# A change to a kernel

A Trainium2 kernel in raw Bass. Each change is traced through the code before it is run; then its result is given, and at the end why.

## The inputs

From the reference program:

~~~python
kernel_name = 'mk_rec_standalone_d1_rec_r8_9e02f9'
_drawn_inputs = setup_inputs
def setup_inputs(seed: int=0):
    np.random.seed(seed)
    _w = jnp.asarray
    def _rec_inputs():
        import jax
        import jax.numpy as jnp
        _rk = jax.random.key(seed)
        r_input_data = jax.random.uniform(jax.random.fold_in(_rk, 1), (512, 12500), jnp.float32, 0.0, 1)
        return r_input_data
    r_input_data = _rec_inputs()
    def _L0_rec_setup():
        import jax, jax.numpy as jnp
        import numpy as np
        B, N_DIMS, EMBED_DIM = (1024, 12500, 16)
        H1, H2 = (128, 64)
        def _xavier(key, shape):
            fan_in, fan_out = (shape[-1], shape[-2] if len(shape) > 1 else shape[-1])
            lim = jnp.sqrt(6.0 / (fan_in + fan_out)).astype(jnp.float32)
            return jax.random.uniform(key, shape, jnp.float32, -lim, lim)
        key = jax.random.key(seed)
        ks = jax.random.split(key, 9)
        input_data = jax.random.uniform(ks[0], (B, N_DIMS), jnp.float32)
        W_lin = _xavier(ks[1], (1, N_DIMS))
        b_lin = jnp.zeros((1,), jnp.float32)
        factors = _xavier(ks[2], (N_DIMS, EMBED_DIM))
        W1 = _xavier(ks[3], (H1, EMBED_DIM))
        b1 = jnp.zeros((H1,), jnp.float32)
        W2 = _xavier(ks[4], (H2, H1))
        b2 = jnp.zeros((H2,), jnp.float32)
        W3 = _xavier(ks[5], (1, H2))
        b3 = jnp.zeros((1,), jnp.float32)
        return {'input_data': input_data, 'W_lin': W_lin, 'b_lin': b_lin, 'factors': factors, 'W1': W1, 'b1': b1, 'W2': W2, 'b2': b2, 'W3': W3, 'b3': b3}
    _L0_rec_all = _L0_rec_setup()
    _L0_rec_in = {k: v for k, v in _L0_rec_all.items() if k in ('W_lin', 'b_lin', 'factors', 'W1', 'b1', 'W2', 'b2', 'W3', 'b3')}
    del _L0_rec_all
    return {'r_input_data': r_input_data, 'L0_rec_W_lin': _L0_rec_in['W_lin'], 'L0_rec_b_lin': _L0_rec_in['b_lin'], 'L0_rec_factors': _L0_rec_in['factors'], 'L0_rec_W1': _L0_rec_in['W1'], 'L0_rec_b1': _L0_rec_in['b1'], 'L0_rec_W2': _L0_rec_in['W2'], 'L0_rec_b2': _L0_rec_in['b2'], 'L0_rec_W3': _L0_rec_in['W3'], 'L0_rec_b3': _L0_rec_in['b3']}
def setup_inputs(seed=0):
    import zlib
    import numpy as np
    out = dict(_drawn_inputs(seed))
    spreads = {'L0_rec_b1': (0.0, 0.8), 'L0_rec_b2': (0.0, 2.0)}
    factors = {'L0_rec_W2': 4.205,
     'r_input_data': 3.761,
     'L0_rec_W_lin': 8.0,
     'L0_rec_factors': 4.932,
     'L0_rec_W1': 7.117}
    for name, (base, spread) in spreads.items():
        noise = np.random.default_rng([zlib.crc32(name.encode()), seed]).standard_normal(out[name].shape)
        drawn = base * np.exp(spread * noise) if base else spread * noise
        out[name] = jnp.asarray(drawn.astype(out[name].dtype))
    for name, factor in factors.items():
        out[name] = (out[name] * factor).astype(out[name].dtype)
    return out
~~~

## The kernel

This version passes the check below.

~~~python
from contextlib import ExitStack
import concourse.bass as bass
from concourse import mybir
F32 = mybir.dt.float32
BF16 = mybir.dt.bfloat16
ALU = mybir.AluOpType
ACT = mybir.ActivationFunctionType
AX_X = mybir.AxisListType.X
P = 128
B = 512
D = 12500
E = 16
H1, H2 = 128, 64
QUAD = 32
TILES = P // QUAD
HALF = B // 2
BLOCK = B // TILES
CHUNKS = -(-D // P)
LAST_ROWS = D - (CHUNKS - 1) * P
W = E + 1
SHORT = CHUNKS - 1
GROUP = 2 * TILES
RING = 4
SLOTS = 2
GROUPS = 10
HEAD = GROUPS * GROUP
TAIL = (4, 4, 2, 2, 2, 2, 1)
DIRECT = len(TAIL) - 3
TAIL_CHUNKS = sum(TAIL)
assert HEAD + TAIL_CHUNKS == SHORT
C_W1 = 0
C_W2 = C_W1 + H1
C_W3 = C_W2 + H2
C_B1 = C_W3 + 2
C_B2 = C_B1 + 1
C_BIAS = C_B2 + 1
C_LIN = C_BIAS + 1
C_FAC = C_LIN + 1
C_SQ = C_FAC + 1
C_HALF = C_SQ + 1
C_ALL = C_HALF + TILES
def build(nc, weights, x_groups, x_tail, x_short, params, out):
    with ExitStack() as ctx:
        def sb(name, shape, dt=F32):
            return ctx.enter_context(nc.sbuf_tensor(name, shape, dt))
        def psum(name, shape):
            return ctx.enter_context(nc.psum_tensor(name, shape, F32))
        def sem(name):
            return ctx.enter_context(nc.semaphore(name))
        x = sb("x", [P, RING, GROUP * B])
        sq = sb("sq", [P, SLOTS, GROUP * B])
        xt = sb("xt", [P, TAIL_CHUNKS * B])
        sqt = sb("sqt", [P, TAIL_CHUNKS * B])
        xs = sb("xs", [P, B])
        sqs_of_short = sb("sqs_of_short", [P, B])
        w = sb("w", [P, CHUNKS, W])
        fsq = sb("fsq", [P, CHUNKS, E])
        g = sb("g", [P, CHUNKS])
        par = sb("par", [P, C_ALL])
        zeros = sb("zeros", [P, B], BF16)
        warm = sb("warm", [P, 1])
        emb_sb = sb("emb_sb", [P, B])
        sqs_sb = sb("sqs_sb", [P, B])
        h1_sb = sb("h1_sb", [P, B])
        h2_sb = sb("h2_sb", [P, HALF])
        ones = sb("ones", [P, BLOCK])
        s2 = sb("s2", [P, BLOCK])
        sig = sb("sig", [P, BLOCK])
        y = sb("y", [P, BLOCK])
        emb = psum("emb", [P, B])
        sqs = psum("sqs", [P, B])
        h1 = [psum(f"h1_{q}", [P, B]) for q in range(TILES)]
        sums = psum("sums", [P, B])
        fin = psum("fin", [P, B])
        w_loaded = sem("w_loaded")
        loaded = [sem(f"loaded{r}") for r in range(RING)]
        tail_loaded = [sem(f"tail_loaded{t}") for t in range(len(TAIL))]
        par_loaded = sem("par_loaded")
        short_loaded = sem("short_loaded")
        zeros_set = sem("zeros_set")
        short_squared = sem("short_squared")
        groups_used = sem("groups_used")
        act_squared = sem("act_squared")
        dve_squared = sem("dve_squared")
        fsq_done = sem("fsq_done")
        g_done = sem("g_done")
        emb_done = sem("emb_done")
        sqs_done = sem("sqs_done")
        emb_copied = sem("emb_copied")
        sqs_copied = sem("sqs_copied")
        h1_done = sem("h1_done")
        h1_relu = [sem(f"h1_relu{q}") for q in range(TILES)]
        h2_done = sem("h2_done")
        h2_relu = sem("h2_relu")
        ones_set = sem("ones_set")
        sums_done = sem("sums_done")
        s2_done = sem("s2_done")
        fin_done = sem("fin_done")
        sig_done = sem("sig_done")
        y_done = sem("y_done")
        stored = sem("stored")
        tail = [(t, sum(TAIL[:t]), n) for t, n in enumerate(TAIL)]
        def h1_of(q):
            return h1[q][:, 0:BLOCK], h1_sb[:, q * BLOCK:(q + 1) * BLOCK]
        def h2_of(q):
            rows = slice(q % 2 * H2, (q % 2 + 1) * H2)
            bank = (emb, h1[0])[q // 2]
            return bank[rows, 0:BLOCK], h2_sb[rows, q // 2 * BLOCK:(q // 2 + 1) * BLOCK]
        b1 = par[:, C_B1:C_B1 + 1]
        def b2(q):
            return par[q % 2 * H2:(q % 2 + 1) * H2, C_B2:C_B2 + 1]
        block = ctx.enter_context(nc.Block())
        @block.sync
        def _(sp):
            sp.dma_start(w[:, :, :], weights).then_inc(w_loaded, 16)
            sp.dma_start(xs[0:LAST_ROWS, :], x_short).then_inc(short_loaded, 16)
            for k in range(GROUPS):
                if k >= RING:
                    sp.wait_ge(groups_used, k - RING + 1)
                sp.dma_start(x[:, k % RING, :], x_groups[k]).then_inc(loaded[k % RING], 16)
                if k == 0:
                    sp.dma_start(par[:, :], params).then_inc(par_loaded, 16)
            for t, c, n in tail:
                sp.dma_start(xt[:, c * B:(c + n) * B], x_tail[:, c * B:(c + n) * B]).then_inc(tail_loaded[t], 16)
            sp.wait_ge(y_done, 1)
            sp.dma_start(out.rearrange("(q b) -> q b", b=BLOCK), y[::QUAD, :]).then_inc(stored, 16)
            sp.wait_ge(stored, 16)
        @block.gpsimd
        def _(pool):
            nc.gpsimd.memset(zeros[:, :], 0.0).then_inc(zeros_set, 1)
            nc.gpsimd.memset(ones[:, :], 1.0).then_inc(ones_set, 1)
        @block.scalar
        def _(act):
            nc.scalar.activation(warm[:, :], nc.const_aps.tensor(0.0, (P, 1), F32), ACT.Sigmoid)
            act.wait_ge(short_loaded, 16)
            nc.scalar.activation(sqs_of_short[0:LAST_ROWS, :], xs[0:LAST_ROWS, :], ACT.Square).then_inc(short_squared, 1)
            for k in range(GROUPS):
                act.wait_ge(loaded[k % RING], 16 * (k // RING + 1))
                if k >= SLOTS:
                    act.wait_ge(groups_used, k - SLOTS + 1)
                nc.scalar.activation(sq[:, k % SLOTS, 0:GROUP * B // 2], x[:, k % RING, 0:GROUP * B // 2],
                                     ACT.Square).then_inc(act_squared, 1)
            for t, c, n in tail:
                act.wait_ge(tail_loaded[t], 16)
                half = slice(c * B, c * B + n * HALF)
                nc.scalar.activation(sqt[:, half], xt[:, half], ACT.Square).then_inc(act_squared, 1)
            act.wait_ge(emb_done, 1)
            for q in range(TILES):
                cols = slice(q * BLOCK, (q + 1) * BLOCK)
                nc.scalar.copy(emb_sb[:, cols], emb[:, cols]).then_inc(emb_copied, 1)
            act.wait_ge(par_loaded, 16)
            for q in range(1, TILES, 2):
                act.wait_ge(h1_done, q + 1)
                src, dst = h1_of(q)
                nc.scalar.activation(dst, src, ACT.Relu, bias=b1).then_inc(h1_relu[q], 1)
            act.wait_ge(sums_done, 1)
            nc.scalar.activation(s2[:, :], sums[:, 0:BLOCK], ACT.Square).then_inc(s2_done, 1)
            for q in range(1, TILES, 2):
                act.wait_ge(h2_done, q + 1)
                src, dst = h2_of(q)
                nc.scalar.activation(dst, src, ACT.Relu, bias=b2(q)).then_inc(h2_relu, 1)
            act.wait_ge(fin_done, 1)
            nc.scalar.activation(sig[:, :], fin[:, 0:BLOCK], ACT.Sigmoid).then_inc(sig_done, 1)
        @block.vector
        def _(dve):
            def square(dst, src, done):
                nc.vector.tensor_tensor(dst, src, src, ALU.mult).then_inc(done, 1)
            dve.wait_ge(w_loaded, 16)
            nc.vector.scalar_tensor_tensor(out=fsq[:, :, :], in0=w[:, :, 0:E], scalar=-0.5, in1=w[:, :, 0:E],
                                           op0=ALU.mult, op1=ALU.mult).then_inc(fsq_done, 1)
            dve.wait_ge(fsq_done, 1)
            nc.vector.tensor_reduce(g[:, :], fsq[:, :, :], AX_X, ALU.add).then_inc(g_done, 1)
            for k in range(GROUPS):
                dve.wait_ge(loaded[k % RING], 16 * (k // RING + 1))
                if k >= SLOTS:
                    dve.wait_ge(groups_used, k - SLOTS + 1)
                square(sq[:, k % SLOTS, GROUP * B // 2:], x[:, k % RING, GROUP * B // 2:], dve_squared)
            for t, c, n in tail:
                dve.wait_ge(tail_loaded[t], 16)
                half = slice(c * B + n * HALF, (c + n) * B)
                square(sqt[:, half], xt[:, half], dve_squared)
                if t == DIRECT:
                    dve.wait_ge(sqs_done, 1)
                    nc.vector.tensor_copy(sqs_sb[:, :], sqs[:, :]).then_inc(sqs_copied, 1)
            dve.wait_ge(par_loaded, 16)
            def relu(tiles, b, done):
                src, dst = tiles
                nc.vector.tensor_scalar(dst, src, b, 0.0, ALU.add, ALU.max).then_inc(done, 1)
            for q in range(0, TILES, 2):
                dve.wait_ge(h1_done, q + 1)
                relu(h1_of(q), b1, h1_relu[q])
            for q in range(0, TILES, 2):
                dve.wait_ge(h2_done, q + 1)
                relu(h2_of(q), b2(q), h2_relu)
            dve.wait_ge(sig_done, 1)
            nc.vector.tensor_scalar(y[:, :], sig[:, :], 5.0, 0.5, ALU.mult, ALU.add).then_inc(y_done, 1)
        @block.tensor
        def _(pe):
            def add(acc, weights, data):
                return nc.tensor.matmul(acc, weights, data, start=False, stop=True, skip_group_check=True)
            pe.wait_ge(zeros_set, 1)
            for acc in (emb, sqs):
                for q in range(TILES):
                    nc.tensor.matmul(acc[QUAD * q:QUAD * (q + 1), :], zeros[:, 0:QUAD], zeros[:, :],
                                     start=True, stop=True)
            for acc in (sums, fin):
                nc.tensor.matmul(acc[:, 0:BLOCK], zeros[:, 0:P], zeros[:, 0:BLOCK], start=True, stop=True)
            def products(acc, lhs, width, data, n):
                pieces = max(1, TILES // n)
                step = B // pieces
                for c in range(n):
                    for k in range(pieces):
                        q = QUAD * ((c * pieces + k) % TILES)
                        last = add(acc[q:q + width, k * step:(k + 1) * step], lhs(c),
                                   data[:, c * B + k * step:c * B + (k + 1) * step])
                return last
            def factors(first):
                return lambda c: w[:, first + c, :]
            def sums_of_squares(first):
                return lambda c: g[:, first + c:first + c + 1]
            pe.wait_ge(w_loaded, 16)
            pe.wait_ge(short_loaded, 16)
            add(emb[0:W, :], w[0:LAST_ROWS, SHORT, :], xs[0:LAST_ROWS, :])
            pe.wait_ge(g_done, 1)
            pe.wait_ge(short_squared, 1)
            add(sqs[0:1, :], g[0:LAST_ROWS, SHORT:SHORT + 1], sqs_of_short[0:LAST_ROWS, :])
            for k in range(GROUPS):
                pe.wait_ge(loaded[k % RING], 16 * (k // RING + 1))
                products(emb, factors(k * GROUP), W, x[:, k % RING, :], GROUP)
                pe.wait_ge(act_squared, k + 1)
                pe.wait_ge(dve_squared, k + 1)
                products(sqs, sums_of_squares(k * GROUP), 1, sq[:, k % SLOTS, :], GROUP).then_inc(groups_used, 1)
            def row_product(acc, column, data):
                for q in range(TILES):
                    last = add(acc[QUAD * q:QUAD * q + 1, 0:BLOCK], column(q), data(q))
                return last
            def par_column(c):
                return par[:, c:c + 1]
            def block_of(t):
                return lambda q: t[:, q * BLOCK:(q + 1) * BLOCK]
            def tail_products(t):
                _, c, n = tail[t]
                pe.wait_ge(tail_loaded[t], 16)
                return products(emb, factors(HEAD + c), W, xt[:, c * B:(c + n) * B], n)
            def tail_square_products(t):
                _, c, n = tail[t]
                pe.wait_ge(act_squared, GROUPS + t + 1)
                pe.wait_ge(dve_squared, GROUPS + t + 1)
                if t < DIRECT:
                    return products(sqs, sums_of_squares(HEAD + c), 1, sqt[:, c * B:(c + n) * B], n)
                for k in range(c, c + n):
                    last = row_product(fin, lambda q: g[:, HEAD + k:HEAD + k + 1],
                                       lambda q: sqt[:, k * B + q * BLOCK:k * B + (q + 1) * BLOCK])
                return last
            pe.wait_ge(par_loaded, 16)
            pe.wait_ge(ones_set, 1)
            row_product(fin, lambda q: par_column(C_BIAS), lambda q: ones[:, :])
            for t in range(DIRECT):
                tail_products(t)
                last = tail_square_products(t)
            last.then_inc(sqs_done, 1)
            for t in range(DIRECT, len(TAIL) - 2):
                tail_products(t)
                tail_square_products(t)
            pe.wait_ge(sqs_copied, 1)
            row_product(fin, lambda q: par_column(C_SQ), block_of(sqs_sb))
            tail_products(len(TAIL) - 2)
            tail_products(len(TAIL) - 1).then_inc(emb_done, 1)
            tail_square_products(len(TAIL) - 2)
            tail_square_products(len(TAIL) - 1)
            for q in range(TILES):
                pe.wait_ge(emb_copied, q + 1)
                nc.tensor.matmul(h1_of(q)[0], par[:, C_W1:C_W1 + H1], emb_sb[:, q * BLOCK:(q + 1) * BLOCK],
                                 start=True, stop=True).then_inc(h1_done, 1)
            row_product(sums, lambda q: par_column(C_FAC), block_of(emb_sb)).then_inc(sums_done, 1)
            for q in range(TILES):
                pe.wait_ge(h1_relu[q], 1)
                nc.tensor.matmul(h2_of(q)[0], par[:, C_W2:C_W2 + H2], h1_of(q)[1],
                                 start=True, stop=True).then_inc(h2_done, 1)
            row_product(fin, lambda q: par_column(C_LIN), block_of(emb_sb))
            pe.wait_ge(s2_done, 1)
            row_product(fin, lambda q: par_column(C_HALF + q), lambda q: s2[:, :])
            pe.wait_ge(h2_relu, TILES)
            row_product(fin, lambda q: par_column(C_W3 + q % 2),
                        lambda q: h2_sb[:, q // 2 * BLOCK:(q // 2 + 1) * BLOCK]).then_inc(fin_done, 1)
def kernel(r_input_data, L0_rec_W_lin, L0_rec_b_lin, L0_rec_factors, L0_rec_W1, L0_rec_b1,
           L0_rec_W2, L0_rec_b2, L0_rec_W3, L0_rec_b3):
    import numpy as np
    import concourse.bacc as bacc
    from concourse.bass_utils import run_bass_kernel_spmd
    xt = np.asarray(r_input_data).T
    x_groups = np.ascontiguousarray(
        xt[:HEAD * P].reshape(GROUPS, GROUP, P, B).transpose(0, 2, 1, 3).reshape(GROUPS, P, GROUP * B))
    x_tail = np.ascontiguousarray(
        xt[HEAD * P:SHORT * P].reshape(TAIL_CHUNKS, P, B).transpose(1, 0, 2).reshape(P, -1))
    x_short = np.ascontiguousarray(xt[SHORT * P:])
    weights = np.zeros((CHUNKS * P, W), np.float32)
    weights[:D, 0:E] = np.asarray(L0_rec_factors)
    weights[:D, E] = np.asarray(L0_rec_W_lin)[0]
    weights = np.ascontiguousarray(weights.reshape(CHUNKS, P, W).transpose(1, 0, 2))
    params = np.zeros((P, C_ALL), np.float32)
    for q in range(0, P, QUAD):
        params[q:q + E, C_W1:C_W1 + H1] = np.asarray(L0_rec_W1).T
        params[q + E, C_LIN] = 1
        params[q:q + E, C_FAC] = 1
        params[q, C_SQ] = 1
        params[q, C_HALF + q // QUAD] = 0.5
    params[:, C_W2:C_W2 + H2] = np.asarray(L0_rec_W2).T
    params[:, C_B1] = np.asarray(L0_rec_b1)
    for h in range(2):
        params[h * H2:(h + 1) * H2, C_W3 + h] = np.asarray(L0_rec_W3)[0]
        params[h * H2:(h + 1) * H2, C_B2] = np.asarray(L0_rec_b2)
    params[0, C_BIAS] = np.asarray(L0_rec_b_lin)[0]
    params[1, C_BIAS] = np.asarray(L0_rec_b3)[0]
    nc = bacc.Bacc("TRN2", target_bir_lowering=False, num_devices=1)
    arrays = {"weights": weights, "x_groups": x_groups, "x_tail": x_tail, "x_short": x_short, "params": params}
    args = [nc.dram_tensor(name, a.shape, F32, kind="ExternalInput").ap() for name, a in arrays.items()]
    args.append(nc.dram_tensor("out", (B,), F32, kind="ExternalOutput").ap())
    build(nc, *args)
    return run_bass_kernel_spmd(nc, [arrays], core_ids=[0]).results[0]["out"]
~~~

## The check

Each version is built for the chip and then run in the instruction-level simulator with its race detector on. The run must end, and the outputs must be finite and agree with the reference within bounds. A version can fail by a data race, a semaphore race, a deadlock, NaN or inf, wrong values, a read of memory that it has not written, or a refusal by the build. The simulator fills memory that was never written with NaN and refuses most reads of bytes that still belong to an earlier tile.

## Change 1, to the kernel above

~~~diff
--- before.py
+++ after.py
@@ -13,33 +13,32 @@
 H1, H2 = 128, 64
 QUAD = 32
 TILES = P // QUAD
+BLOCK = B // TILES
 HALF = B // 2
-BLOCK = B // TILES
 CHUNKS = -(-D // P)
 LAST_ROWS = D - (CHUNKS - 1) * P
 W = E + 1
-SHORT = CHUNKS - 1
-GROUP = 2 * TILES
-RING = 4
-SLOTS = 2
-GROUPS = 10
-HEAD = GROUPS * GROUP
-TAIL = (4, 4, 2, 2, 2, 2, 1)
-DIRECT = len(TAIL) - 3
-TAIL_CHUNKS = sum(TAIL)
-assert HEAD + TAIL_CHUNKS == SHORT
+GROUP = TILES
+XW = GROUP * B
+ROW = XW + GROUP * W
+RING = 3
+LAPS = 7
+LOOPED = LAPS * RING
+GROUPS = LOOPED + RING
+assert GROUPS * GROUP + 2 == CHUNKS
+ENDS = (P, LAST_ROWS)
+SQUARES = ((0, XW // 2), (XW // 2, XW))
 C_W1 = 0
 C_W2 = C_W1 + H1
 C_W3 = C_W2 + H2
-C_B1 = C_W3 + 2
-C_B2 = C_B1 + 1
-C_BIAS = C_B2 + 1
-C_LIN = C_BIAS + 1
+C_B2 = C_W3 + 2
+C_LIN = C_B2 + 1
 C_FAC = C_LIN + 1
 C_SQ = C_FAC + 1
 C_HALF = C_SQ + 1
 C_ALL = C_HALF + TILES
-def build(nc, weights, x_groups, x_tail, x_short, params, out):
+ONE_LIN, ONE = 30, 31
+def build(nc, groups, end0, end1, params, out):
     with ExitStack() as ctx:
         def sb(name, shape, dt=F32):
             return ctx.enter_context(nc.sbuf_tensor(name, shape, dt))
@@ -47,23 +46,22 @@
             return ctx.enter_context(nc.psum_tensor(name, shape, F32))
         def sem(name):
             return ctx.enter_context(nc.semaphore(name))
-        x = sb("x", [P, RING, GROUP * B])
-        sq = sb("sq", [P, SLOTS, GROUP * B])
-        xt = sb("xt", [P, TAIL_CHUNKS * B])
-        sqt = sb("sqt", [P, TAIL_CHUNKS * B])
-        xs = sb("xs", [P, B])
-        sqs_of_short = sb("sqs_of_short", [P, B])
-        w = sb("w", [P, CHUNKS, W])
-        fsq = sb("fsq", [P, CHUNKS, E])
-        g = sb("g", [P, CHUNKS])
+        xw = sb("xw", [P, RING, ROW])
+        sq = sb("sq", [P, RING, XW])
+        fsq = sb("fsq", [P, RING, GROUP * E])
+        xe = sb("xe", [P, 2, B + W])
+        sqe = sb("sqe", [P, 2, B])
+        fsqe = sb("fsqe", [P, 2, E])
+        g = sb("g", [P, GROUP + 2])
         par = sb("par", [P, C_ALL])
-        zeros = sb("zeros", [P, B], BF16)
+        pick = sb("pick", [QUAD, P], BF16)
+        ones = sb("ones", [QUAD, B], BF16)
+        zeros = sb("zeros", [QUAD, B], BF16)
         warm = sb("warm", [P, 1])
         emb_sb = sb("emb_sb", [P, B])
         sqs_sb = sb("sqs_sb", [P, B])
         h1_sb = sb("h1_sb", [P, B])
         h2_sb = sb("h2_sb", [P, HALF])
-        ones = sb("ones", [P, BLOCK])
         s2 = sb("s2", [P, BLOCK])
         sig = sb("sig", [P, BLOCK])
         y = sb("y", [P, BLOCK])
@@ -72,90 +70,86 @@
         h1 = [psum(f"h1_{q}", [P, B]) for q in range(TILES)]
         sums = psum("sums", [P, B])
         fin = psum("fin", [P, B])
-        w_loaded = sem("w_loaded")
         loaded = [sem(f"loaded{r}") for r in range(RING)]
-        tail_loaded = [sem(f"tail_loaded{t}") for t in range(len(TAIL))]
+        end_loaded = [sem(f"end_loaded{t}") for t in range(2)]
         par_loaded = sem("par_loaded")
-        short_loaded = sem("short_loaded")
-        zeros_set = sem("zeros_set")
-        short_squared = sem("short_squared")
-        groups_used = sem("groups_used")
+        cleared = sem("cleared")
+        inits_set = sem("inits_set")
         act_squared = sem("act_squared")
         dve_squared = sem("dve_squared")
+        embedded = sem("embedded")
+        squares_used = sem("squares_used")
         fsq_done = sem("fsq_done")
         g_done = sem("g_done")
-        emb_done = sem("emb_done")
-        sqs_done = sem("sqs_done")
-        emb_copied = sem("emb_copied")
         sqs_copied = sem("sqs_copied")
+        emb_copied = [sem(f"emb_copied{q}") for q in range(TILES)]
         h1_done = sem("h1_done")
         h1_relu = [sem(f"h1_relu{q}") for q in range(TILES)]
         h2_done = sem("h2_done")
         h2_relu = sem("h2_relu")
-        ones_set = sem("ones_set")
         sums_done = sem("sums_done")
         s2_done = sem("s2_done")
         fin_done = sem("fin_done")
         sig_done = sem("sig_done")
         y_done = sem("y_done")
         stored = sem("stored")
-        tail = [(t, sum(TAIL[:t]), n) for t, n in enumerate(TAIL)]
-        def h1_of(q):
-            return h1[q][:, 0:BLOCK], h1_sb[:, q * BLOCK:(q + 1) * BLOCK]
+        def factors(r):
+            return xw[:, r, XW:ROW].rearrange("p (c k) -> p c k", k=W)[:, :, 0:E]
+        def quarter(q):
+            return slice(q * BLOCK, (q + 1) * BLOCK)
         def h2_of(q):
             rows = slice(q % 2 * H2, (q % 2 + 1) * H2)
             bank = (emb, h1[0])[q // 2]
             return bank[rows, 0:BLOCK], h2_sb[rows, q // 2 * BLOCK:(q // 2 + 1) * BLOCK]
-        b1 = par[:, C_B1:C_B1 + 1]
         def b2(q):
             return par[q % 2 * H2:(q % 2 + 1) * H2, C_B2:C_B2 + 1]
         block = ctx.enter_context(nc.Block())
         @block.sync
         def _(sp):
-            sp.dma_start(w[:, :, :], weights).then_inc(w_loaded, 16)
-            sp.dma_start(xs[0:LAST_ROWS, :], x_short).then_inc(short_loaded, 16)
-            for k in range(GROUPS):
-                if k >= RING:
-                    sp.wait_ge(groups_used, k - RING + 1)
-                sp.dma_start(x[:, k % RING, :], x_groups[k]).then_inc(loaded[k % RING], 16)
-                if k == 0:
+            for n in range(GROUPS):
+                if n >= RING:
+                    sp.wait_ge(embedded, n - RING + 1)
+                    sp.wait_ge(act_squared, n - RING + 1)
+                    sp.wait_ge(dve_squared, n - RING + 1)
+                sp.dma_start(xw[:, n % RING, :], groups[n]).then_inc(loaded[n % RING], 16)
+                if n == RING - 1:
                     sp.dma_start(par[:, :], params).then_inc(par_loaded, 16)
-            for t, c, n in tail:
-                sp.dma_start(xt[:, c * B:(c + n) * B], x_tail[:, c * B:(c + n) * B]).then_inc(tail_loaded[t], 16)
+            for t, end in enumerate((end0, end1)):
+                sp.dma_start(xe[0:ENDS[t], t, :], end).then_inc(end_loaded[t], 16)
             sp.wait_ge(y_done, 1)
             sp.dma_start(out.rearrange("(q b) -> q b", b=BLOCK), y[::QUAD, :]).then_inc(stored, 16)
             sp.wait_ge(stored, 16)
         @block.gpsimd
         def _(pool):
-            nc.gpsimd.memset(zeros[:, :], 0.0).then_inc(zeros_set, 1)
-            nc.gpsimd.memset(ones[:, :], 1.0).then_inc(ones_set, 1)
+            nc.gpsimd.memset(pick[:, :], 0.0).then_inc(cleared, 1)
+            nc.gpsimd.memset(ones[:, :], 0.0).then_inc(cleared, 1)
+            nc.gpsimd.memset(zeros[:, :], 0.0).then_inc(inits_set, 1)
+            pool.wait_ge(cleared, 2)
+            nc.gpsimd.memset(pick[0:1, ONE_LIN:ONE + 1], 1.0).then_inc(inits_set, 1)
+            nc.gpsimd.memset(ones[0:1, :], 1.0).then_inc(inits_set, 1)
         @block.scalar
         def _(act):
             nc.scalar.activation(warm[:, :], nc.const_aps.tensor(0.0, (P, 1), F32), ACT.Sigmoid)
-            act.wait_ge(short_loaded, 16)
-            nc.scalar.activation(sqs_of_short[0:LAST_ROWS, :], xs[0:LAST_ROWS, :], ACT.Square).then_inc(short_squared, 1)
-            for k in range(GROUPS):
-                act.wait_ge(loaded[k % RING], 16 * (k // RING + 1))
-                if k >= SLOTS:
-                    act.wait_ge(groups_used, k - SLOTS + 1)
-                nc.scalar.activation(sq[:, k % SLOTS, 0:GROUP * B // 2], x[:, k % RING, 0:GROUP * B // 2],
-                                     ACT.Square).then_inc(act_squared, 1)
-            for t, c, n in tail:
-                act.wait_ge(tail_loaded[t], 16)
-                half = slice(c * B, c * B + n * HALF)
-                nc.scalar.activation(sqt[:, half], xt[:, half], ACT.Square).then_inc(act_squared, 1)
-            act.wait_ge(emb_done, 1)
+            a, b = SQUARES[0]
+            for n in range(GROUPS):
+                r = n % RING
+                act.wait_ge(loaded[r], 16 * (n // RING + 1))
+                if n >= RING:
+                    act.wait_ge(squares_used, n - RING + 1)
+                nc.scalar.activation(sq[:, r, a:b], xw[:, r, a:b], ACT.Square).then_inc(act_squared, 1)
+            for t, rows in enumerate(ENDS):
+                act.wait_ge(end_loaded[t], 16)
+                nc.scalar.activation(sqe[0:rows, t, 0:HALF], xe[0:rows, t, 0:HALF], ACT.Square).then_inc(act_squared, 1)
+            act.wait_ge(embedded, GROUPS + 2)
             for q in range(TILES):
-                cols = slice(q * BLOCK, (q + 1) * BLOCK)
-                nc.scalar.copy(emb_sb[:, cols], emb[:, cols]).then_inc(emb_copied, 1)
-            act.wait_ge(par_loaded, 16)
-            for q in range(1, TILES, 2):
+                nc.scalar.copy(emb_sb[:, quarter(q)], emb[:, quarter(q)]).then_inc(emb_copied[q], 1)
+            for q in (2, 3):
                 act.wait_ge(h1_done, q + 1)
-                src, dst = h1_of(q)
-                nc.scalar.activation(dst, src, ACT.Relu, bias=b1).then_inc(h1_relu[q], 1)
+                nc.scalar.activation(h1_sb[:, quarter(q)], h1[q][:, 0:BLOCK], ACT.Relu).then_inc(h1_relu[q], 1)
             act.wait_ge(sums_done, 1)
             nc.scalar.activation(s2[:, :], sums[:, 0:BLOCK], ACT.Square).then_inc(s2_done, 1)
-            for q in range(1, TILES, 2):
+            act.wait_ge(par_loaded, 16)
+            for q in (2, 3):
                 act.wait_ge(h2_done, q + 1)
                 src, dst = h2_of(q)
                 nc.scalar.activation(dst, src, ACT.Relu, bias=b2(q)).then_inc(h2_relu, 1)
@@ -163,125 +157,125 @@
             nc.scalar.activation(sig[:, :], fin[:, 0:BLOCK], ACT.Sigmoid).then_inc(sig_done, 1)
         @block.vector
         def _(dve):
-            def square(dst, src, done):
-                nc.vector.tensor_tensor(dst, src, src, ALU.mult).then_inc(done, 1)
-            dve.wait_ge(w_loaded, 16)
-            nc.vector.scalar_tensor_tensor(out=fsq[:, :, :], in0=w[:, :, 0:E], scalar=-0.5, in1=w[:, :, 0:E],
-                                           op0=ALU.mult, op1=ALU.mult).then_inc(fsq_done, 1)
-            dve.wait_ge(fsq_done, 1)
-            nc.vector.tensor_reduce(g[:, :], fsq[:, :, :], AX_X, ALU.add).then_inc(g_done, 1)
-            for k in range(GROUPS):
-                dve.wait_ge(loaded[k % RING], 16 * (k // RING + 1))
-                if k >= SLOTS:
-                    dve.wait_ge(groups_used, k - SLOTS + 1)
-                square(sq[:, k % SLOTS, GROUP * B // 2:], x[:, k % RING, GROUP * B // 2:], dve_squared)
-            for t, c, n in tail:
-                dve.wait_ge(tail_loaded[t], 16)
-                half = slice(c * B + n * HALF, (c + n) * B)
-                square(sqt[:, half], xt[:, half], dve_squared)
-                if t == DIRECT:
-                    dve.wait_ge(sqs_done, 1)
-                    nc.vector.tensor_copy(sqs_sb[:, :], sqs[:, :]).then_inc(sqs_copied, 1)
+            def factor_squares(dst, f):
+                return nc.vector.scalar_tensor_tensor(out=dst, in0=f, scalar=-0.5, in1=f, op0=ALU.mult, op1=ALU.mult)
+            def square(dst, src):
+                nc.vector.tensor_tensor(dst, src, src, ALU.mult).then_inc(dve_squared, 1)
+            a, b = SQUARES[1]
+            for n in range(GROUPS):
+                r = n % RING
+                dve.wait_ge(loaded[r], 16 * (n // RING + 1))
+                if n >= RING:
+                    dve.wait_ge(squares_used, n - RING + 1)
+                slot = fsq[:, r, :].rearrange("p (c k) -> p c k", k=E)
+                factor_squares(slot, factors(r)).then_inc(fsq_done, 1)
+                square(sq[:, r, a:b], xw[:, r, a:b])
+            dve.wait_ge(fsq_done, GROUPS)
+            slot = fsq[:, (GROUPS - 1) % RING, :].rearrange("p (c k) -> p c k", k=E)
+            nc.vector.tensor_reduce(g[:, 0:GROUP], slot, AX_X, ALU.add).then_inc(g_done, 1)
+            for t, rows in enumerate(ENDS):
+                dve.wait_ge(end_loaded[t], 16)
+                factor_squares(fsqe[0:rows, t, :], xe[0:rows, t, B:B + E]).then_inc(fsq_done, 1)
+                square(sqe[0:rows, t, HALF:B], xe[0:rows, t, HALF:B])
+                dve.wait_ge(fsq_done, GROUPS + t + 1)
+                nc.vector.tensor_reduce(g[0:rows, GROUP + t:GROUP + t + 1], fsqe[0:rows, t, :],
+                                        AX_X, ALU.add).then_inc(g_done, 1)
+            dve.wait_ge(squares_used, GROUPS - 1)
+            nc.vector.tensor_copy(sqs_sb[:, :], sqs[:, :]).then_inc(sqs_copied, 1)
+            for q in (0, 1):
+                dve.wait_ge(h1_done, q + 1)
+                nc.vector.tensor_scalar(h1_sb[:, quarter(q)], h1[q][:, 0:BLOCK], 0.0, None, ALU.max).then_inc(h1_relu[q], 1)
             dve.wait_ge(par_loaded, 16)
-            def relu(tiles, b, done):
-                src, dst = tiles
-                nc.vector.tensor_scalar(dst, src, b, 0.0, ALU.add, ALU.max).then_inc(done, 1)
-            for q in range(0, TILES, 2):
-                dve.wait_ge(h1_done, q + 1)
-                relu(h1_of(q), b1, h1_relu[q])
-            for q in range(0, TILES, 2):
+            for q in (0, 1):
                 dve.wait_ge(h2_done, q + 1)
-                relu(h2_of(q), b2(q), h2_relu)
+                src, dst = h2_of(q)
+                nc.vector.tensor_scalar(dst, src, b2(q), 0.0, ALU.add, ALU.max).then_inc(h2_relu, 1)
             dve.wait_ge(sig_done, 1)
             nc.vector.tensor_scalar(y[:, :], sig[:, :], 5.0, 0.5, ALU.mult, ALU.add).then_inc(y_done, 1)
         @block.tensor
         def _(pe):
             def add(acc, weights, data):
                 return nc.tensor.matmul(acc, weights, data, start=False, stop=True, skip_group_check=True)
-            pe.wait_ge(zeros_set, 1)
+            pe.wait_ge(inits_set, 3)
             for acc in (emb, sqs):
-                for q in range(TILES):
-                    nc.tensor.matmul(acc[QUAD * q:QUAD * (q + 1), :], zeros[:, 0:QUAD], zeros[:, :],
-                                     start=True, stop=True)
+                nc.tensor.matmul(acc[:, :], pick[:, :], ones[:, :], start=True, stop=True)
             for acc in (sums, fin):
                 nc.tensor.matmul(acc[:, 0:BLOCK], zeros[:, 0:P], zeros[:, 0:BLOCK], start=True, stop=True)
-            def products(acc, lhs, width, data, n):
-                pieces = max(1, TILES // n)
-                step = B // pieces
-                for c in range(n):
-                    for k in range(pieces):
-                        q = QUAD * ((c * pieces + k) % TILES)
-                        last = add(acc[q:q + width, k * step:(k + 1) * step], lhs(c),
-                                   data[:, c * B + k * step:c * B + (k + 1) * step])
+            def emb_products(r):
+                for c in range(GROUP):
+                    last = add(emb[QUAD * c:QUAD * c + W, :], xw[:, r, XW + c * W:XW + (c + 1) * W],
+                               xw[:, r, c * B:(c + 1) * B])
                 return last
-            def factors(first):
-                return lambda c: w[:, first + c, :]
-            def sums_of_squares(first):
-                return lambda c: g[:, first + c:first + c + 1]
-            pe.wait_ge(w_loaded, 16)
-            pe.wait_ge(short_loaded, 16)
-            add(emb[0:W, :], w[0:LAST_ROWS, SHORT, :], xs[0:LAST_ROWS, :])
+            def square_products(r):
+                for c in range(GROUP):
+                    last = add(sqs[QUAD * c:QUAD * c + E, :], fsq[:, r, c * E:(c + 1) * E],
+                               sq[:, r, c * B:(c + 1) * B])
+                return last
+            with pe.Fori(0, LAPS) as lap:
+                for r in range(RING):
+                    n = lap * RING + r
+                    pe.wait_ge(loaded[r], (lap + 1) * 16)
+                    emb_products(r).then_inc(embedded, 1)
+                    pe.wait_ge(act_squared, n + 1)
+                    pe.wait_ge(dve_squared, n + 1)
+                    square_products(r).then_inc(squares_used, 1)
+            def column(c):
+                return par[:, c:c + 1]
+            def by_quarters(acc, width, weights, data, rows=P):
+                for q in range(TILES):
+                    last = add(acc[QUAD * q:QUAD * q + width, quarter(q)], weights[0:rows, :], data[0:rows, quarter(q)])
+                return last
+            def row_product(acc, weights, data):
+                for q in range(TILES):
+                    last = add(acc[QUAD * q:QUAD * q + 1, 0:BLOCK], weights(q), data(q))
+                return last
+            def quarters(t):
+                return lambda q: t[:, quarter(q)]
+            for n in range(LOOPED, GROUPS):
+                r = n % RING
+                pe.wait_ge(loaded[r], 16 * (n // RING + 1))
+                emb_products(r).then_inc(embedded, 1)
+                if n < GROUPS - 1:
+                    pe.wait_ge(act_squared, n + 1)
+                    pe.wait_ge(dve_squared, n + 1)
+                    square_products(r).then_inc(squares_used, 1)
+            for t, rows in enumerate(ENDS):
+                pe.wait_ge(end_loaded[t], 16)
+                by_quarters(emb, W, xe[:, t, B:B + W], xe[:, t, 0:B], rows).then_inc(embedded, 1)
+            def end_squares(c, squares, k, rows=P):
+                row_product(fin, lambda q: g[0:rows, k:k + 1], lambda q: squares[0:rows, quarter(q)])
+            def group_squares(c):
+                end_squares(c, sq[:, (GROUPS - 1) % RING, c * B:(c + 1) * B], c)
+            pe.wait_ge(act_squared, GROUPS)
+            pe.wait_ge(dve_squared, GROUPS)
             pe.wait_ge(g_done, 1)
-            pe.wait_ge(short_squared, 1)
-            add(sqs[0:1, :], g[0:LAST_ROWS, SHORT:SHORT + 1], sqs_of_short[0:LAST_ROWS, :])
-            for k in range(GROUPS):
-                pe.wait_ge(loaded[k % RING], 16 * (k // RING + 1))
-                products(emb, factors(k * GROUP), W, x[:, k % RING, :], GROUP)
-                pe.wait_ge(act_squared, k + 1)
-                pe.wait_ge(dve_squared, k + 1)
-                products(sqs, sums_of_squares(k * GROUP), 1, sq[:, k % SLOTS, :], GROUP).then_inc(groups_used, 1)
-            def row_product(acc, column, data):
-                for q in range(TILES):
-                    last = add(acc[QUAD * q:QUAD * q + 1, 0:BLOCK], column(q), data(q))
-                return last
-            def par_column(c):
-                return par[:, c:c + 1]
-            def block_of(t):
-                return lambda q: t[:, q * BLOCK:(q + 1) * BLOCK]
-            def tail_products(t):
-                _, c, n = tail[t]
-                pe.wait_ge(tail_loaded[t], 16)
-                return products(emb, factors(HEAD + c), W, xt[:, c * B:(c + n) * B], n)
-            def tail_square_products(t):
-                _, c, n = tail[t]
+            group_squares(0)
+            group_squares(1)
+            pe.wait_ge(par_loaded, 16)
+            for q in range(TILES):
+                pe.wait_ge(emb_copied[q], 1)
+                nc.tensor.matmul(h1[q][:, 0:BLOCK], par[:, C_W1:C_W1 + H1], emb_sb[:, quarter(q)],
+                                 start=True, stop=True).then_inc(h1_done, 1)
+            row_product(sums, lambda q: column(C_FAC), quarters(emb_sb)).then_inc(sums_done, 1)
+            group_squares(2)
+            for q in range(TILES):
+                if q == 2:
+                    group_squares(3)
+                pe.wait_ge(h1_relu[q], 1)
+                nc.tensor.matmul(h2_of(q)[0], par[:, C_W2:C_W2 + H2], h1_sb[:, quarter(q)],
+                                 start=True, stop=True).then_inc(h2_done, 1)
+            row_product(fin, lambda q: column(C_LIN), quarters(emb_sb))
+            for t, rows in enumerate(ENDS):
                 pe.wait_ge(act_squared, GROUPS + t + 1)
                 pe.wait_ge(dve_squared, GROUPS + t + 1)
-                if t < DIRECT:
-                    return products(sqs, sums_of_squares(HEAD + c), 1, sqt[:, c * B:(c + n) * B], n)
-                for k in range(c, c + n):
-                    last = row_product(fin, lambda q: g[:, HEAD + k:HEAD + k + 1],
-                                       lambda q: sqt[:, k * B + q * BLOCK:k * B + (q + 1) * BLOCK])
-                return last
-            pe.wait_ge(par_loaded, 16)
-            pe.wait_ge(ones_set, 1)
-            row_product(fin, lambda q: par_column(C_BIAS), lambda q: ones[:, :])
-            for t in range(DIRECT):
-                tail_products(t)
-                last = tail_square_products(t)
-            last.then_inc(sqs_done, 1)
-            for t in range(DIRECT, len(TAIL) - 2):
-                tail_products(t)
-                tail_square_products(t)
+                pe.wait_ge(g_done, t + 2)
+                end_squares(t, sqe[:, t, :], GROUP + t, rows)
             pe.wait_ge(sqs_copied, 1)
-            row_product(fin, lambda q: par_column(C_SQ), block_of(sqs_sb))
-            tail_products(len(TAIL) - 2)
-            tail_products(len(TAIL) - 1).then_inc(emb_done, 1)
-            tail_square_products(len(TAIL) - 2)
-            tail_square_products(len(TAIL) - 1)
-            for q in range(TILES):
-                pe.wait_ge(emb_copied, q + 1)
-                nc.tensor.matmul(h1_of(q)[0], par[:, C_W1:C_W1 + H1], emb_sb[:, q * BLOCK:(q + 1) * BLOCK],
-                                 start=True, stop=True).then_inc(h1_done, 1)
-            row_product(sums, lambda q: par_column(C_FAC), block_of(emb_sb)).then_inc(sums_done, 1)
-            for q in range(TILES):
-                pe.wait_ge(h1_relu[q], 1)
-                nc.tensor.matmul(h2_of(q)[0], par[:, C_W2:C_W2 + H2], h1_of(q)[1],
-                                 start=True, stop=True).then_inc(h2_done, 1)
-            row_product(fin, lambda q: par_column(C_LIN), block_of(emb_sb))
+            row_product(fin, lambda q: column(C_SQ), quarters(sqs_sb))
             pe.wait_ge(s2_done, 1)
-            row_product(fin, lambda q: par_column(C_HALF + q), lambda q: s2[:, :])
+            row_product(fin, lambda q: column(C_HALF + q), lambda q: s2[:, :])
             pe.wait_ge(h2_relu, TILES)
-            row_product(fin, lambda q: par_column(C_W3 + q % 2),
+            row_product(fin, lambda q: column(C_W3 + q % 2),
                         lambda q: h2_sb[:, q // 2 * BLOCK:(q // 2 + 1) * BLOCK]).then_inc(fin_done, 1)
 def kernel(r_input_data, L0_rec_W_lin, L0_rec_b_lin, L0_rec_factors, L0_rec_W1, L0_rec_b1,
            L0_rec_W2, L0_rec_b2, L0_rec_W3, L0_rec_b3):
@@ -289,31 +283,29 @@
     import concourse.bacc as bacc
     from concourse.bass_utils import run_bass_kernel_spmd
     xt = np.asarray(r_input_data).T
-    x_groups = np.ascontiguousarray(
-        xt[:HEAD * P].reshape(GROUPS, GROUP, P, B).transpose(0, 2, 1, 3).reshape(GROUPS, P, GROUP * B))
-    x_tail = np.ascontiguousarray(
-        xt[HEAD * P:SHORT * P].reshape(TAIL_CHUNKS, P, B).transpose(1, 0, 2).reshape(P, -1))
-    x_short = np.ascontiguousarray(xt[SHORT * P:])
-    weights = np.zeros((CHUNKS * P, W), np.float32)
-    weights[:D, 0:E] = np.asarray(L0_rec_factors)
-    weights[:D, E] = np.asarray(L0_rec_W_lin)[0]
-    weights = np.ascontiguousarray(weights.reshape(CHUNKS, P, W).transpose(1, 0, 2))
+    weights = np.concatenate([np.asarray(L0_rec_factors), np.asarray(L0_rec_W_lin).T], axis=1)
+    full = GROUPS * GROUP * P
+    groups = np.concatenate([
+        xt[:full].reshape(GROUPS, GROUP, P, B).transpose(0, 2, 1, 3).reshape(GROUPS, P, XW),
+        weights[:full].reshape(GROUPS, GROUP, P, W).transpose(0, 2, 1, 3).reshape(GROUPS, P, GROUP * W)], axis=2)
+    rows = np.concatenate([xt[full:], weights[full:]], axis=1)
+    end0, end1 = np.ascontiguousarray(rows[:P]), np.ascontiguousarray(rows[P:])
     params = np.zeros((P, C_ALL), np.float32)
     for q in range(0, P, QUAD):
         params[q:q + E, C_W1:C_W1 + H1] = np.asarray(L0_rec_W1).T
         params[q + E, C_LIN] = 1
         params[q:q + E, C_FAC] = 1
-        params[q, C_SQ] = 1
+        params[q:q + E, C_SQ] = 1
         params[q, C_HALF + q // QUAD] = 0.5
+    params[ONE, C_W1:C_W1 + H1] = np.asarray(L0_rec_b1)
     params[:, C_W2:C_W2 + H2] = np.asarray(L0_rec_W2).T
-    params[:, C_B1] = np.asarray(L0_rec_b1)
     for h in range(2):
         params[h * H2:(h + 1) * H2, C_W3 + h] = np.asarray(L0_rec_W3)[0]
         params[h * H2:(h + 1) * H2, C_B2] = np.asarray(L0_rec_b2)
-    params[0, C_BIAS] = np.asarray(L0_rec_b_lin)[0]
-    params[1, C_BIAS] = np.asarray(L0_rec_b3)[0]
+    params[ONE_LIN, C_LIN] = np.asarray(L0_rec_b_lin)[0]
+    params[ONE, C_LIN] = np.asarray(L0_rec_b3)[0]
     nc = bacc.Bacc("TRN2", target_bir_lowering=False, num_devices=1)
-    arrays = {"weights": weights, "x_groups": x_groups, "x_tail": x_tail, "x_short": x_short, "params": params}
+    arrays = {"groups": groups, "end0": end0, "end1": end1, "params": params}
     args = [nc.dram_tensor(name, a.shape, F32, kind="ExternalInput").ap() for name, a in arrays.items()]
     args.append(nc.dram_tensor("out", (B,), F32, kind="ExternalOutput").ap())
     build(nc, *args)
~~~

### Trace

1. The hunks in order.
- Constants: `GROUP = 4`, `XW = 2048`, `ROW = 2116`, `RING = 3`, `LAPS = 7`, `LOOPED = 21`, `GROUPS = 24`; the tail constants go; `C_B1` and `C_BIAS` go; `ONE_LIN, ONE = 30, 31`.
- Buffers: `xw`, `sq`, `fsq` in three slots; `xe`, `sqe`, `fsqe` for two ends; `g` of 6 columns; bf16 `pick`, `ones`, `zeros` on 32 partitions.
- Semaphores: `embedded`, `squares_used`, `end_loaded`, `cleared`, `inits_set`, and `emb_copied` as a list.
- SP, Pool, ACT, DVE and PE programs rewritten; PE gets `pe.Fori(0, LAPS)`.
- Host: factors travel beside the x rows; biases move into params rows 30 and 31.

2. Shapes. 12500 rows make 98 chunks, and 24·4 + 2 = 98, so the assert holds. `LAST_ROWS` = 12500 − 97·128 = 84. `full` = 12288, which leaves 212 rows: 128 for `end0` and 84 for `end1`, each 529 wide. `groups` is [24, 128, 2048 + 68] and matches `ROW`. `W_lin.T` is [12500, 1], so `weights` is 17 wide. The new buffers are smaller than those removed, so space is no issue. PSUM still holds eight one-bank tensors.

3. Initial values. Is everything in `emb` and `sqs` written before `start=False`? `matmul(acc[:, :], pick[:, :], ones[:, :], start=True)` has K = 32, M = 128, N = 512: one whole bank on four quadrants. Its result is `pick[0, m]`, so rows 30 and 31 become 1 and the rest 0. Chunk outputs cover rows 32c to 32c+16, so rows 30 and 31 survive. The bits are set everywhere and later matmuls add, as the Trainium skill (PSUM) states for a write without `first_mm`.

4. Pool order. The zero fills of `pick` and `ones` raise `cleared` to 2, and `pool.wait_ge(cleared, 2)` precedes the one-row fills. `inits_set` needs all three increments before `pe.wait_ge(inits_set, 3)` passes, whatever their order. The waits for 2 and 3 need all the increments of `cleared` and `inits_set`, so no semaphore ambiguity exists here.

5. Slot reuse by DMA. At n = 3 SP waits for `embedded`, `act_squared` and `dve_squared` at 1: group 0 was read by PE, ACT and DVE. At n = 12 all three must reach 10, covering group 9 in slot 0. At n = 23 they must reach 21, covering group 20 in slot 2. DVE reads factors in `factor_squares` before `square`, but only the square raises `dve_squared`. Is the earlier read covered? VectorE's queue is strict FIFO, and the DRAIN section makes an unheld start earlier possible but gives no out-of-order finish. The square works on 1024 elements after 64; its finish last follows from the single streaming pipe. Each load of a slot also waits for all consumers of the prior one, so `loaded[r]` never has two transfers in flight.

6. The same question for `fsq` as a PE operand: PE waits `dve_squared >= n + 1`, not `fsq_done`. The write of 64 elements precedes a 1024-element instruction in the same queue whose completion is awaited. This is a completion increment on a later DVE instruction, not on a sequencer nop. The Trainium skill (VectorE) warns of a stale read by the next DVE instruction; PE is separated by the entire later square. It closes, with a little doubt about how strictly the detector views it.

7. PE loop by hand. Lap 0, r = 0: `loaded[0] >= 16`, `embedded` to 1, squares waited at 1, `squares_used` to 1. Lap 3, r = 1: n = 10, `loaded[1] >= 64`; slot 1 loads are n = 1, 4, 7, 10, four of them. Lap 6, r = 2: n = 20, `loaded[2] >= 112`, seven loads. After it, n = 21 waits for 128 on slot 0, the eighth load. `squares_used` reaches 21, then 23 through n = 22. Whether register expressions are accepted by `wait_ge` rests on the builder; nothing printed contradicts it.

8. `sq` and `fsq` reuse. ACT and DVE at n = 3 wait `squares_used >= 1`; at n = 12 they wait for 10, which covers group 9; at n = 23 they wait for 21, reached at loop end. Group 23 stays in slot 2 until `group_squares`, and the ends write their squares to `sqe` and `fsqe`, not to `sq` or `fsq`. It closes.

9. The last group and ends. `dve.wait_ge(fsq_done, GROUPS)` needs 24, exactly the number raised by then. The reduce writes `g[:, 0:4]` and `g_done` is 1. End 0 waits 25, end 1 waits 26; `g_done` becomes 2 and 3. PE waits `t + 2`. End 1 operands are limited to 84 rows in `xe`, `sqe` and `g`, so unwritten partitions 84 to 127 are not read. The two halves of `sqe` are covered by both squared counts at 25 and 26.

10. `sqs` read: DVE waits `squares_used >= 23`; PE writes group 23's squares into `fin`, never `sqs`. No bank collision. `emb` read: ACT waits `embedded >= 26` = 21 + 3 + 2, the final write.

11. Head banks. PE waits all four `emb_copied` before any h2 matmul, so h2 q = 0, 1 into `emb` follow every copy. q = 2, 3 go to `h1[0]`, whose DVE read completed by `h1_relu[0]`. DVE reads rows 0:64 of `emb` while PE may write rows 64:128: different quadrants, which the Trainium skill (PSUM) measured clean. ACT in `h1[0]` repeats the pattern. `sums` and `fin` are read after their last writes.

12. Deadlock. PE's h1 needs the emb copies, after ACT's end squares, which need only loads. DVE's h1 relus need the `sqs` copy, which needs count 23, issued before. ACT does relus 2 and 3, then `s2`, then h2 relus 2 and 3; PE issues h1, `sums`, then h2 in that order. Nothing loops back.

13. Arithmetic. `sqs` row e holds −0.5·Σf²x², and `C_SQ` now selects q to q+15, omitting rows 30 and 31. Row 31 times `params[31, C_W1:]` adds b1 once per column, since only quadrant 0 has it. `C_LIN` adds b_lin from row 30 and b3 from row 31. `C_FAC` is zero there. Each end's column quarter q lands in quadrant q, and all quadrants are summed. The half factor column still picks row 32q of `s2`. Group 23 and the ends reach `fin` through `g`, already scaled by −0.5. All terms appear once.

14. Operands. `tensor_scalar(..., 0.0, None, ALU.max)` reads one PSUM input and writes SBUF. `by_quarters` outputs start at 0, 32, 64, 96. Pool touches SBUF only. All are legal by what is printed.

15. Weighing. No fault was met. The riskiest new access is PE's read of `fsq[:, r, ...]` without `fsq_done`, closed by `pe.wait_ge(dve_squared, n + 1)` on the later instruction of the same in-order queue. The residual risk lies there and in register-valued waits in `pe.Fori`. The forecast is a pass.

Verdict before the run: it passes the check (chance of passing: 84 in 100).

### Result

The version passed the check.

## Why change 1 passed

A near version failed with a data race:

~~~text
PsumBankConflict: PSUM bank conflict (core 0): DVE READ(emb) and the earlier Activation READ(emb) both use PSUM bank 0, partitions 0-31, and nothing orders them: the earlier instruction is Activation instruction #29 and engine DVE is only synchronized with Activation instructions through #24.
Prior Instruction I-231 : ACT TensorCopy out=[dt.float32@emb_sb_set+384:[[512, 128], [1, 128]]] in=[dt.float32@emb_set+384:[[512, 128], [1, 128]]]  update:S[emb_copied3]++1
Current Instruction I-353 : DVE TensorCopy wait:S[embedded]>=26 out=[dt.float32@emb_sb_set:[[512, 128], [1, 128]]] in=[dt.float32@emb_set:[[512, 128], [1, 128]]]  update:S[emb_copied0]++1
~~~

From that version to this one:

~~~diff
--- before.py
+++ after.py
@@ -142,7 +142,7 @@
                 nc.scalar.activation(sqe[0:rows, t, 0:HALF], xe[0:rows, t, 0:HALF], ACT.Square).then_inc(act_squared, 1)
             act.wait_ge(embedded, GROUPS + 2)
-            for q in (1, 3):
+            for q in range(TILES):
                 nc.scalar.copy(emb_sb[:, quarter(q)], emb[:, quarter(q)]).then_inc(emb_copied[q], 1)
-            for q in (1, 3):
+            for q in (2, 3):
                 act.wait_ge(h1_done, q + 1)
                 nc.scalar.activation(h1_sb[:, quarter(q)], h1[q][:, 0:BLOCK], ACT.Relu).then_inc(h1_relu[q], 1)
@@ -150,5 +150,5 @@
             nc.scalar.activation(s2[:, :], sums[:, 0:BLOCK], ACT.Square).then_inc(s2_done, 1)
             act.wait_ge(par_loaded, 16)
-            for q in (1, 3):
+            for q in (2, 3):
                 act.wait_ge(h2_done, q + 1)
                 src, dst = h2_of(q)
@@ -181,14 +181,11 @@
                 nc.vector.tensor_reduce(g[0:rows, GROUP + t:GROUP + t + 1], fsqe[0:rows, t, :],
                                         AX_X, ALU.add).then_inc(g_done, 1)
-            dve.wait_ge(embedded, GROUPS + 2)
-            for q in (0, 2):
-                nc.vector.tensor_copy(emb_sb[:, quarter(q)], emb[:, quarter(q)]).then_inc(emb_copied[q], 1)
             dve.wait_ge(squares_used, GROUPS - 1)
             nc.vector.tensor_copy(sqs_sb[:, :], sqs[:, :]).then_inc(sqs_copied, 1)
-            for q in (0, 2):
+            for q in (0, 1):
                 dve.wait_ge(h1_done, q + 1)
                 nc.vector.tensor_scalar(h1_sb[:, quarter(q)], h1[q][:, 0:BLOCK], 0.0, None, ALU.max).then_inc(h1_relu[q], 1)
             dve.wait_ge(par_loaded, 16)
-            for q in (0, 2):
+            for q in (0, 1):
                 dve.wait_ge(h2_done, q + 1)
                 src, dst = h2_of(q)
~~~

The likeliest break was the evacuation of `emb`. All four copies now stand on ACT, behind `act.wait_ge(embedded, GROUPS + 2)`: `for q in range(TILES):` with `nc.scalar.copy(emb_sb[:, quarter(q)], emb[:, quarter(q)])`.

In the near version ACT copied quarters 1 and 3 and DVE copied 0 and 2. Both engines waited only for `embedded` at 26, and neither waited for the other. The message names that pair: ACT reading columns 384 to 511 (I-231) and DVE reading columns 0 to 127 (I-353), on all 128 partitions of bank 0. Disjoint columns and two reads do not help. The deciding rule comes from the message, and the Trainium skill (PSUM) agrees: two engines on one bank and quadrant must be ordered, reads included. That page measured ScalarE read with VectorE read raising the error on trn2. These two kernels on a chip: not run.

In the passing version DVE first reads `emb` for h2 tile 0. The chain is ACT copies, then `pe.wait_ge(emb_copied[q], 1)` for all four, then the h2 matmul, then `dve.wait_ge(h2_done, q + 1)`. So every ACT copy precedes it.

The trace in hindsight. The forecast was right. Step 11 holds the deciding chain: "PE waits all four `emb_copied` before any h2 matmul". Together with `h2_done` it orders ACT's copies before DVE's read of `emb`, but the trace applied it to PE's write and never asked whether ACT and DVE could read that bank together. Step 10 checked ACT's read only against PE's writes, and step 15 ranked `fsq` as the riskiest access. 

The recounts hold: 26 = 21 + 3 + 2, waits of 64, 112 and 128, and `squares_used` at 23. The pass settles, for the simulator, step 6's doubt about `fsq` without `fsq_done`, and step 7's guess that `wait_ge` accepts register expressions in `pe.Fori`.

To carry over. When PSUM evacuation is placed on or split between ACT and DVE, list every engine that reads each bank and quadrant and find the semaphore chain between each pair, since two unordered reads of disjoint columns already conflict.
